# Order of the ScalarE stream in a hand-synchronised DLRM/CIN tower: placement of the layer-0 row sums of the first step around the start of the step loop

A Trainium2 kernel in raw Bass, reviewed for correctness before it was run.

## The reference

~~~python
import numpy as np
import jax
import jax.numpy as jnp
def _softmax(x, axis=-1):
    return jax.nn.softmax(x, axis=axis)
def _gelu(x):
    return jax.nn.gelu(x, approximate=True)
def _silu(x):
    return jax.nn.silu(x)
def _sigmoid(x):
    return jax.nn.sigmoid(x)
def _layernorm(x, axis=-1, eps=1e-05):
    m = jnp.mean(x, axis=axis, keepdims=True)
    v = jnp.var(x, axis=axis, keepdims=True)
    return (x - m) / jnp.sqrt(v + eps)
def _scatter_add(tgt, idx, src, axis=0):
    return tgt.at[idx].add(src)
def _segment_sum(src, seg, n):
    return jax.ops.segment_sum(src, seg, n)
kernel_name = 'mk_dlrm_tower_d1_rec_r8_dcca1a'
def setup_inputs(seed: int=0):
    np.random.seed(seed)
    _w = jnp.asarray
    def _rec_inputs():
        import jax
        import jax.numpy as jnp
        _tk = jax.random.key(seed)
        dense_ctx = jax.random.normal(jax.random.fold_in(_tk, 190), (1024, 16), jnp.float32)
        ids = jnp.stack([jax.random.randint(jax.random.fold_in(_tk, 200 + f), (1024,), 0, v, jnp.int32) for f, v in enumerate([12500, 1250, 12500, 125000, 12500, 1250, 1250, 1000, 1000, 1250, 12500, 12500, 125000, 125000, 1250, 12500, 12500, 125000, 1250, 1000, 1000, 125000, 125000, 125000, 125000, 1000, 12500, 125000, 12500, 1250, 125000, 1000])], axis=1)
        tbl_0 = 0.05 * jax.random.normal(jax.random.fold_in(_tk, 500 + 0), (12500, 16), jnp.float32)
        tbl_1 = 0.05 * jax.random.normal(jax.random.fold_in(_tk, 500 + 1), (1250, 16), jnp.float32)
        tbl_2 = 0.05 * jax.random.normal(jax.random.fold_in(_tk, 500 + 2), (12500, 16), jnp.float32)
        tbl_3 = 0.05 * jax.random.normal(jax.random.fold_in(_tk, 500 + 3), (125000, 16), jnp.float32)
        tbl_4 = 0.05 * jax.random.normal(jax.random.fold_in(_tk, 500 + 4), (12500, 16), jnp.float32)
        tbl_5 = 0.05 * jax.random.normal(jax.random.fold_in(_tk, 500 + 5), (1250, 16), jnp.float32)
        tbl_6 = 0.05 * jax.random.normal(jax.random.fold_in(_tk, 500 + 6), (1250, 16), jnp.float32)
        tbl_7 = 0.05 * jax.random.normal(jax.random.fold_in(_tk, 500 + 7), (1000, 16), jnp.float32)
        tbl_8 = 0.05 * jax.random.normal(jax.random.fold_in(_tk, 500 + 8), (1000, 16), jnp.float32)
        tbl_9 = 0.05 * jax.random.normal(jax.random.fold_in(_tk, 500 + 9), (1250, 16), jnp.float32)
        tbl_10 = 0.05 * jax.random.normal(jax.random.fold_in(_tk, 500 + 10), (12500, 16), jnp.float32)
        tbl_11 = 0.05 * jax.random.normal(jax.random.fold_in(_tk, 500 + 11), (12500, 16), jnp.float32)
        tbl_12 = 0.05 * jax.random.normal(jax.random.fold_in(_tk, 500 + 12), (125000, 16), jnp.float32)
        tbl_13 = 0.05 * jax.random.normal(jax.random.fold_in(_tk, 500 + 13), (125000, 16), jnp.float32)
        tbl_14 = 0.05 * jax.random.normal(jax.random.fold_in(_tk, 500 + 14), (1250, 16), jnp.float32)
        tbl_15 = 0.05 * jax.random.normal(jax.random.fold_in(_tk, 500 + 15), (12500, 16), jnp.float32)
        tbl_16 = 0.05 * jax.random.normal(jax.random.fold_in(_tk, 500 + 16), (12500, 16), jnp.float32)
        tbl_17 = 0.05 * jax.random.normal(jax.random.fold_in(_tk, 500 + 17), (125000, 16), jnp.float32)
        tbl_18 = 0.05 * jax.random.normal(jax.random.fold_in(_tk, 500 + 18), (1250, 16), jnp.float32)
        tbl_19 = 0.05 * jax.random.normal(jax.random.fold_in(_tk, 500 + 19), (1000, 16), jnp.float32)
        tbl_20 = 0.05 * jax.random.normal(jax.random.fold_in(_tk, 500 + 20), (1000, 16), jnp.float32)
        tbl_21 = 0.05 * jax.random.normal(jax.random.fold_in(_tk, 500 + 21), (125000, 16), jnp.float32)
        tbl_22 = 0.05 * jax.random.normal(jax.random.fold_in(_tk, 500 + 22), (125000, 16), jnp.float32)
        tbl_23 = 0.05 * jax.random.normal(jax.random.fold_in(_tk, 500 + 23), (125000, 16), jnp.float32)
        tbl_24 = 0.05 * jax.random.normal(jax.random.fold_in(_tk, 500 + 24), (125000, 16), jnp.float32)
        tbl_25 = 0.05 * jax.random.normal(jax.random.fold_in(_tk, 500 + 25), (1000, 16), jnp.float32)
        tbl_26 = 0.05 * jax.random.normal(jax.random.fold_in(_tk, 500 + 26), (12500, 16), jnp.float32)
        tbl_27 = 0.05 * jax.random.normal(jax.random.fold_in(_tk, 500 + 27), (125000, 16), jnp.float32)
        tbl_28 = 0.05 * jax.random.normal(jax.random.fold_in(_tk, 500 + 28), (12500, 16), jnp.float32)
        tbl_29 = 0.05 * jax.random.normal(jax.random.fold_in(_tk, 500 + 29), (1250, 16), jnp.float32)
        tbl_30 = 0.05 * jax.random.normal(jax.random.fold_in(_tk, 500 + 30), (125000, 16), jnp.float32)
        tbl_31 = 0.05 * jax.random.normal(jax.random.fold_in(_tk, 500 + 31), (1000, 16), jnp.float32)
        _rk = jax.random.fold_in(_tk, 7)
        W_top1 = 0.0693375 * jax.random.normal(jax.random.fold_in(_tk, 801), (208, 512), jnp.float32)
        W_top2 = 0.0441942 * jax.random.normal(jax.random.fold_in(_tk, 802), (512, 256), jnp.float32)
        W_top3 = 0.0625 * jax.random.normal(jax.random.fold_in(_tk, 803), (256, 1), jnp.float32)
        b_top1 = jnp.zeros((512,), jnp.float32)
        b_top2 = jnp.zeros((256,), jnp.float32)
        return (dense_ctx, ids, tbl_0, tbl_1, tbl_2, tbl_3, tbl_4, tbl_5, tbl_6, tbl_7, tbl_8, tbl_9, tbl_10, tbl_11, tbl_12, tbl_13, tbl_14, tbl_15, tbl_16, tbl_17, tbl_18, tbl_19, tbl_20, tbl_21, tbl_22, tbl_23, tbl_24, tbl_25, tbl_26, tbl_27, tbl_28, tbl_29, tbl_30, tbl_31, W_top1, b_top1, W_top2, b_top2, W_top3)
    dense_ctx, ids, tbl_0, tbl_1, tbl_2, tbl_3, tbl_4, tbl_5, tbl_6, tbl_7, tbl_8, tbl_9, tbl_10, tbl_11, tbl_12, tbl_13, tbl_14, tbl_15, tbl_16, tbl_17, tbl_18, tbl_19, tbl_20, tbl_21, tbl_22, tbl_23, tbl_24, tbl_25, tbl_26, tbl_27, tbl_28, tbl_29, tbl_30, tbl_31, W_top1, b_top1, W_top2, b_top2, W_top3 = _rec_inputs()
    def _L0_rec_setup():
        import jax, jax.numpy as jnp
        import numpy as np
        B, M, D = (2048, 32, 16)
        LAYERS = [64, 64, 64]
        key = jax.random.key(seed)
        ks = jax.random.split(key, 4)
        inp = {'embeddings': jax.random.normal(ks[0], (B, M, D), dtype=jnp.float32)}
        hk_1 = M
        for i, hk in enumerate(LAYERS):
            scale = (2.0 / (M * hk_1 + hk)) ** 0.5
            inp[f'W{i}'] = jax.random.normal(ks[i + 1], (M, hk_1, hk), dtype=jnp.float32) * scale
            hk_1 = hk
        return inp
    _L0_rec_all = _L0_rec_setup()
    _L0_rec_in = {k: v for k, v in _L0_rec_all.items() if k in ('W0', 'W1', 'W2')}
    del _L0_rec_all
    return {'dense_ctx': dense_ctx, 'ids': ids, 'tbl_0': tbl_0, 'tbl_1': tbl_1, 'tbl_2': tbl_2, 'tbl_3': tbl_3, 'tbl_4': tbl_4, 'tbl_5': tbl_5, 'tbl_6': tbl_6, 'tbl_7': tbl_7, 'tbl_8': tbl_8, 'tbl_9': tbl_9, 'tbl_10': tbl_10, 'tbl_11': tbl_11, 'tbl_12': tbl_12, 'tbl_13': tbl_13, 'tbl_14': tbl_14, 'tbl_15': tbl_15, 'tbl_16': tbl_16, 'tbl_17': tbl_17, 'tbl_18': tbl_18, 'tbl_19': tbl_19, 'tbl_20': tbl_20, 'tbl_21': tbl_21, 'tbl_22': tbl_22, 'tbl_23': tbl_23, 'tbl_24': tbl_24, 'tbl_25': tbl_25, 'tbl_26': tbl_26, 'tbl_27': tbl_27, 'tbl_28': tbl_28, 'tbl_29': tbl_29, 'tbl_30': tbl_30, 'tbl_31': tbl_31, 'W_top1': W_top1, 'b_top1': b_top1, 'W_top2': W_top2, 'b_top2': b_top2, 'W_top3': W_top3, 'L0_rec_W0': _L0_rec_in['W0'], 'L0_rec_W1': _L0_rec_in['W1'], 'L0_rec_W2': _L0_rec_in['W2']}
def reference(dense_ctx, ids, tbl_0, tbl_1, tbl_2, tbl_3, tbl_4, tbl_5, tbl_6, tbl_7, tbl_8, tbl_9, tbl_10, tbl_11, tbl_12, tbl_13, tbl_14, tbl_15, tbl_16, tbl_17, tbl_18, tbl_19, tbl_20, tbl_21, tbl_22, tbl_23, tbl_24, tbl_25, tbl_26, tbl_27, tbl_28, tbl_29, tbl_30, tbl_31, W_top1, b_top1, W_top2, b_top2, W_top3, L0_rec_W0, L0_rec_W1, L0_rec_W2):
    import jax
    import jax.numpy as jnp
    def _L0_rec_ref(embeddings, W0, W1, W2):
        import jax, jax.numpy as jnp
        import numpy as np
        B, M, D = (2048, 32, 16)
        LAYERS = [64, 64, 64]
        x0 = embeddings
        xk = x0
        outs = []
        for W in (W0, W1, W2):
            xk = jax.nn.relu(jnp.einsum('bmd,bhd,mhk->bkd', x0, xk, W))
            outs.append(jnp.sum(xk, axis=2))
        return jnp.concatenate(outs, axis=1)
    e = jnp.stack([tbl_0[ids[:, 0]], tbl_1[ids[:, 1]], tbl_2[ids[:, 2]], tbl_3[ids[:, 3]], tbl_4[ids[:, 4]], tbl_5[ids[:, 5]], tbl_6[ids[:, 6]], tbl_7[ids[:, 7]], tbl_8[ids[:, 8]], tbl_9[ids[:, 9]], tbl_10[ids[:, 10]], tbl_11[ids[:, 11]], tbl_12[ids[:, 12]], tbl_13[ids[:, 13]], tbl_14[ids[:, 14]], tbl_15[ids[:, 15]], tbl_16[ids[:, 16]], tbl_17[ids[:, 17]], tbl_18[ids[:, 18]], tbl_19[ids[:, 19]], tbl_20[ids[:, 20]], tbl_21[ids[:, 21]], tbl_22[ids[:, 22]], tbl_23[ids[:, 23]], tbl_24[ids[:, 24]], tbl_25[ids[:, 25]], tbl_26[ids[:, 26]], tbl_27[ids[:, 27]], tbl_28[ids[:, 28]], tbl_29[ids[:, 29]], tbl_30[ids[:, 30]], tbl_31[ids[:, 31]]], axis=1)
    z = _L0_rec_ref(e, L0_rec_W0, L0_rec_W1, L0_rec_W2)
    z = z.reshape(z.shape[0], -1)
    h = jnp.concatenate([z, dense_ctx], axis=1)
    h = jnp.maximum(h @ W_top1 + b_top1, 0.0)
    h = jnp.maximum(h @ W_top2 + b_top2, 0.0)
    y = h @ W_top3
    return y
_drawn_inputs = setup_inputs
def setup_inputs(seed=0):
    import zlib
    import numpy as np
    out = dict(_drawn_inputs(seed))
    spreads = {'b_top1': (0.0, 2.0), 'b_top2': (0.0, 0.8)}
    factors = {'tbl_0': 8.0,
     'tbl_1': 8.0,
     'tbl_2': 8.0,
     'tbl_3': 8.0,
     'tbl_4': 8.0,
     'tbl_5': 8.0,
     'tbl_6': 8.0,
     'tbl_7': 8.0,
     'tbl_8': 8.0,
     'tbl_9': 8.0,
     'tbl_10': 8.0,
     'tbl_11': 8.0,
     'tbl_12': 8.0,
     'tbl_13': 8.0,
     'tbl_14': 8.0,
     'tbl_15': 8.0,
     'tbl_16': 8.0,
     'tbl_17': 8.0,
     'tbl_18': 8.0,
     'tbl_19': 8.0,
     'tbl_20': 8.0,
     'tbl_21': 8.0,
     'tbl_22': 8.0,
     'tbl_23': 8.0,
     'tbl_24': 8.0,
     'tbl_25': 8.0,
     'tbl_26': 8.0,
     'tbl_27': 8.0,
     'tbl_28': 8.0,
     'tbl_29': 8.0,
     'tbl_30': 8.0,
     'tbl_31': 8.0,
     'L0_rec_W0': 3.626,
     'L0_rec_W1': 8.0,
     'L0_rec_W2': 8.0,
     'dense_ctx': 7.609}
    for name, (base, spread) in spreads.items():
        noise = np.random.default_rng([zlib.crc32(name.encode()), seed]).standard_normal(out[name].shape)
        drawn = base * np.exp(spread * noise) if base else spread * noise
        out[name] = jnp.asarray(drawn.astype(out[name].dtype))
    for name, factor in factors.items():
        out[name] = (out[name] * factor).astype(out[name].dtype)
    return out
~~~

## The kernel before

This version deadlocked:

~~~text
DeadlockException: Deadlock detected!
simulate(): machine quiescent with 18 timeline(s) still parked — deadlock:
  core 0 I-138: parked on SemWait { wait: SyncWait { sync_type: semaphore, id: 129, ant_name: Some("products"), wait_mode: sem_ge_imm, wait_value: Some(31), wait_reg: None }, receive_overhead_ns: 0 }
  core 0 I-1927: parked on SemWait { wait: SyncWait { sync_type: semaphore, id: 130, ant_name: Some("products_used"), wait_mode: sem_ge_imm, wait_value: Some(21), wait_reg: None }, receive_overhead_ns: 7 }
  core 0 I-1929: parked on DeviceAcquire { device: Engine { engine: DVE, component: WAIT_STAGE }, role: OTHER, parts: DeviceParts { mask: 65535, mode: 0 } }
  core 0 I-2754: parked on SemWait { wait: SyncWait { sync_type: semaphore, id: 140, ant_name: Some("act_summed0"), wait_mode: sem_ge_imm, wait_value: Some(8), wait_reg: None }, receive_overhead_ns: 8 }
  core 0 I-2755: parked on DeviceAcquire { device: Engine { engine: Activation, component: WAIT_STAGE }, role: OTHER, parts: DeviceParts { mask: 65535, mode: 0 } }
  core 0 I-2756: parked on DeviceAcquire { device: Engine { engine: Activation, component: WAIT_STAGE }, role: OTHER, parts: DeviceParts { mask: 65535, mode: 0 } }
  core 0 I-2757: parked on DeviceAcquire { device: Engine { engine: Activation, component: WAIT_STAGE }, role: OTHER, parts: DeviceParts { mask: 65535, mode: 0 } }
[cut]
~~~

~~~python
from contextlib import ExitStack
import concourse.bass as bass
from concourse import mybir
F32 = mybir.dt.float32
I32 = mybir.dt.int32
ALU = mybir.AluOpType
ACT = mybir.ActivationFunctionType
AX_X = mybir.AxisListType.X
P = 128
BATCH = 1024
FIELDS = 32
DIM = 16
MAPS = 64
DENSE = 16
HID1, HID2 = 512, 256
ROWS = [12500, 1250, 12500, 125000, 12500, 1250, 1250, 1000, 1000, 1250, 12500, 12500, 125000, 125000, 1250,
        12500, 12500, 125000, 1250, 1000, 1000, 125000, 125000, 125000, 125000, 1000, 12500, 125000, 12500,
        1250, 125000, 1000]
COLS = BATCH * DIM
HALF = 512
PAIR = 2 * HALF
ROWS_OF = [16, 16, 32] + [64] * 15
STEPS = len(ROWS_OF)
FIRST_ROW = [sum(ROWS_OF[:s]) for s in range(STEPS + 1)]
QUART = P // FIELDS
GATHERS_OF = [n // QUART for n in ROWS_OF]
GATHERS = max(GATHERS_OF)
TILES = FIELDS * MAPS // P
SHIFT = [13, 14, 15, 16] + list(range(1, 13))
LOW = 4
GROUP = 2
X0_ROWS = FIELDS + max(SHIFT)
SLOTS = 24
RING = 4
POOL_RING = 4
POOL_OF = {0: (0, 0), 1: (0, 0), 2: (0, 0), STEPS - 2: (5, 4), STEPS - 1: (5, 4)}
POOL_COUNT = [POOL_OF.get(s, (3, 3)) for s in range(STEPS)]
POOL_BEFORE = {0: [], 3: [2, 3, 5], 4: [2, 3, 4, 5], 5: [2, 3, 4, 5, 5]}
GATHERS_AFTER = {1: [1, 1, 8], 2: [1, 1, 4]}
GATHERED_FIRST = 5
AHEAD = {0: (8, 12), 1: (6, 8), 2: (8, 12), 3: (8, 12)}
def columns(s):
    return slice(DIM * FIRST_ROW[s], DIM * FIRST_ROW[s + 1])
def width(s):
    return DIM * ROWS_OF[s]
def half(s):
    return width(s) // 2
def pool_tiles(s, l):
    return list(range(TILES - POOL_COUNT[s][l - 1], TILES)) if l else []
def groups_of(s, l):
    tiles = list(range(TILES - POOL_COUNT[s][l - 1])) if l else list(range(LOW))
    return [tiles[i:i + GROUP] for i in range(0, len(tiles), GROUP)]
STAGES = [(0, 0)] + [x for s in range(STEPS) for x in ((s, 1), (s + 1, 0), (s, 2)) if x[0] < STEPS]
NUMBER = {x: n for n, x in enumerate(STAGES)}
def before(x):
    return sum(len(groups_of(*y)) for y in STAGES[:NUMBER[x]])
def after(x):
    return before(x) + len(groups_of(*x))
def pool_before(x):
    return sum(len(pool_tiles(*y)) for y in STAGES[:NUMBER[x]])
def pool_after(x):
    return pool_before(x) + len(pool_tiles(*x))
LAST = STEPS - 1
CHUNKS = [(0, 6), (6, 10), (10, 14), (14, 17), (17, 18)]
FINAL = len(CHUNKS) - 1
FIRST_A, FIRST_B, SECOND_A, SECOND_B, THIRD = range(5)
PIECES = {}
for c, (_, end) in enumerate(CHUNKS[:FINAL]):
    for piece in (FIRST_A, FIRST_B, SECOND_A, SECOND_B, THIRD):
        PIECES.setdefault(end + min(piece, CHUNKS[c + 1][1] - end - 1), []).append((c, piece))
CHUNK_ROWS = [FIRST_ROW[end] - FIRST_ROW[a] for a, end in CHUNKS]
CHUNK_B = max(CHUNK_ROWS)
def runs(c):
    a, end = CHUNKS[c]
    cuts = [a] + [s for s in range(a + 1, end) if ROWS_OF[s] != ROWS_OF[s - 1]] + [end]
    return list(zip(cuts, cuts[1:]))
def inputs_after(c):
    return sum(2 * 3 * len(runs(i)) for i in range(c + 1)) - (2 if c == FINAL else 0)
H1_TILES, H2_TILES = HID1 // P, HID2 // P
SIGNALS_OF_CHUNK = 5
PIECES_OF_CHUNK = H1_TILES + H2_TILES + 1
def taken_before(s):
    return sum(2 if piece in (FIRST_A, FIRST_B) else 1 for i in range(s) for _, piece in PIECES.get(i, []))
def summed2_after(s):
    return FIRST_ROW[min(s + 1, LAST)] // 2 + (1 if s == LAST else 0)
def copies_after(s, l):
    return 4 * sum(1 for i in range(s + 1) if pool_tiles(i, l + 1))
def slot(s, j):
    return (TILES * s + j) % SLOTS
def cin_tower_kernel(nc, table, ids, id_offset, dense_t, w0_a, w0_b, w0_sq, w1, w2,
                     wt1_a, wt1_b, bt1, wt2, bt2, wt3, x0_rows, out):
    with ExitStack() as ctx:
        def sb(name, shape, dt=F32):
            return ctx.enter_context(nc.sbuf_tensor(name, shape, dt))
        def psum(name, shape):
            return ctx.enter_context(nc.psum_tensor(name, shape, F32))
        def sem(name):
            return ctx.enter_context(nc.semaphore(name))
        ids_sb = sb("ids_sb", [P, BATCH // QUART], I32)
        off_sb = sb("off_sb", [P, 1], I32)
        row_sb = sb("row_sb", [P, BATCH // QUART], I32)
        emb = sb("emb", [P, 2, GATHERS * DIM])
        w0s_sb = sb("w0s_sb", [P, LOW, MAPS])
        wsq_sb = sb("wsq_sb", [P, MAPS])
        w1_sb = sb("w1_sb", [P, TILES, MAPS])
        w2_sb = sb("w2_sb", [P, TILES, MAPS])
        x0g = sb("x0g", [P, PAIR])
        x0bc = sb("x0bc", [P, SLOTS, PAIR])
        prod = sb("prod", [P, RING, GROUP, PAIR])
        squares = sb("squares", [P, PAIR])
        pool_prod = sb("pool_prod", [P, POOL_RING, PAIR])
        x1_sb = sb("x1_sb", [P, PAIR])
        x2_sb = sb("x2_sb", [P, PAIR])
        relu = sb("relu", [P, 3, HALF])
        spare = sb("spare", [P, HALF])
        z = sb("z", [P, 3, BATCH // 2])
        zt_a = sb("zt_a", [P, CHUNK_B])
        zt_b = sb("zt_b", [MAPS + DENSE, BATCH])
        wt1a_sb = sb("wt1a_sb", [P, HID1])
        wt1b_sb = sb("wt1b_sb", [MAPS + DENSE, HID1])
        wt2_sb = sb("wt2_sb", [P, H1_TILES, HID2])
        h1 = sb("h1", [P, H1_TILES, CHUNK_B])
        h2 = sb("h2", [P, H2_TILES, CHUNK_B])
        y_sb = sb("y_sb", [1, CHUNK_B])
        wt3_sb = sb("wt3_sb", [P, HID2 // P])
        bt1_sb = sb("bt1_sb", [P, HID1 // P])
        bt2_sb = sb("bt2_sb", [P, HID2 // P])
        w0a_in = pool_prod[:, 0, 0:LOW * MAPS].rearrange("p (t k) -> p t k", k=MAPS)
        w0b_in = pool_prod[:, 1, 0:LOW * MAPS].rearrange("p (t k) -> p t k", k=MAPS)
        wsq_in = pool_prod[:, 2, 0:MAPS]
        y_ps = [psum(f"y{i}_ps", [P, HALF]) for i in range(2)]
        x1_ps = psum("x1_ps", [P, 2, HALF])
        x2_ps = psum("x2_ps", [P, 2, HALF])
        x0g_ps = psum("x0g_ps", [P, 2, HALF])
        final_ps = [x0g_ps[:, 0, :], x0g_ps[:, 1, :], x1_ps[:, 0, :], x1_ps[:, 1, :]]
        ids_in = sem("ids_in")
        weights_in = sem("weights_in")
        mlp_in = sem("mlp_in")
        rows_done = sem("rows_done")
        gathered = [sem(f"gathered{i}") for i in range(2)]
        scratch_out = [sem(f"scratch_out{i}") for i in range(2)]
        x0g_in = sem("x0g_in")
        bc_in = [[sem(f"bc_in{i}_{g}") for g in range(TILES // GROUP)] for i in range(2)]
        w0_ready = sem("w0_ready")
        x0g_placed = sem("x0g_placed")
        squared = sem("squared")
        squares_used = sem("squares_used")
        products = sem("products")
        products_used = sem("products_used")
        pool_products = sem("pool_products")
        pool_products_used = sem("pool_products_used")
        spread_done = [sem(f"spread{l}_done") for l in range(2)]
        copied = [sem(f"copied{l}") for l in range(2)]
        relu_done = [sem(f"relu{l}_done") for l in range(3)]
        act_summed = [sem(f"act_summed{l}") for l in range(2)]
        last_summed = [sem(f"last_summed{l}") for l in (1, 2)]
        zt_ready = sem("zt_ready")
        zt_last = sem("zt_last")
        mlp_mm = sem("mlp_mm")
        mlp_act = sem("mlp_act")
        stored = sem("stored")
        def y_bank(x):
            return y_ps[NUMBER[x] % 2]
        block = ctx.enter_context(nc.Block())
        @block.sync
        def _(sp):
            def store_rows(s):
                turn, cols = s % 2, columns(s)
                sp.wait_ge(gathered[turn], 16 * sum(GATHERS_OF[turn:s + 1:2]))
                for a, b in ((0, FIELDS), (FIELDS, X0_ROWS)):
                    sp.dma_start(x0_rows[a:b, cols].rearrange("f (q c) -> f q c", q=QUART),
                                 emb[0:QUART * (b - a), turn, 0:DIM * GATHERS_OF[s]]).then_inc(scratch_out[turn], 16)
            def load_x0g(s):
                sp.wait_ge(scratch_out[s % 2], 32 * (s // 2 + 1))
                if s > 0:
                    sp.wait_ge(x0g_placed, s)
                    sp.wait_ge(squared, s)
                rows = bass.AP(x0_rows.tensor, DIM * FIRST_ROW[s],
                               [[COLS, FIELDS], [QUART * COLS, QUART], [1, width(s)]])
                sp.dma_start(x0g[:, 0:width(s)], rows).then_inc(x0g_in, 16)
            def wait_free(k):
                s, j = divmod(k, TILES)
                if j in pool_tiles(s, 2):
                    sp.wait_ge(pool_products, pool_before((s, 2)) + pool_tiles(s, 2).index(j) + 1)
                else:
                    sp.wait_ge(products, before((s, 2)) + j // GROUP + 1)
            def load_tiles(s):
                store_at, load_at = AHEAD.get(s, (TILES, TILES))
                for j in range(TILES + 1):
                    if s + 1 < STEPS:
                        if j == store_at:
                            store_rows(s + 1)
                        if j == load_at:
                            load_x0g(s + 1)
                    if j == TILES:
                        break
                    k = TILES * s + j
                    if k >= SLOTS:
                        wait_free(k - SLOTS)
                    rows = x0_rows[SHIFT[j]:SHIFT[j] + FIELDS, columns(s)].unsqueeze(1).to_broadcast(
                        [FIELDS, QUART, width(s)])
                    sp.dma_start(x0bc[:, slot(s, j), 0:width(s)], rows).then_inc(bc_in[s % 2][j // GROUP], 16)
            sp.dma_start(ids_sb[:], ids).then_inc(ids_in, 16)
            sp.dma_start(off_sb[:], id_offset).then_inc(ids_in, 16)
            for dst, src in ((w0a_in, w0_a), (w0b_in, w0_b), (wsq_in, w0_sq), (w1_sb[:], w1), (w2_sb[:], w2)):
                sp.dma_start(dst, src).then_inc(weights_in, 16)
            store_rows(0)
            load_x0g(0)
            for s in range(STEPS):
                load_tiles(s)
                if s == 3:
                    for dst, src in ((wt1a_sb[:], wt1_a), (wt1b_sb[:], wt1_b), (wt2_sb[:], wt2), (wt3_sb[:], wt3),
                                     (bt1_sb[:], bt1), (bt2_sb[:], bt2), (zt_b[MAPS:, :], dense_t)):
                        sp.dma_start(dst, src).then_inc(mlp_in, 16)
            sp.wait_ge(stored, 16 * len(CHUNKS))
        @block.gpsimd
        def _(pool):
            def gather(s, a, b):
                turn = s % 2
                if a == 0 and s >= 2:
                    pool.wait_ge(scratch_out[turn], 32 * (s // 2))
                for n in range(a, b):
                    at = FIRST_ROW[s] // QUART + n
                    pool.indirect_dma_start(emb[:, turn, DIM * n:DIM * (n + 1)], None, table,
                                            bass.IndirectOffsetOnAxis(row_sb[:, at:at + 1], 0)
                                            ).then_inc(gathered[turn], 16)
            def layer(s, l, x):
                if not pool_tiles(s, l):
                    return
                gathers = GATHERS_AFTER[l]
                done = 0 if l == 1 else sum(GATHERS_AFTER[1])
                pool.wait_ge(copied[l - 1], copies_after(s, l - 1))
                for k, j in enumerate(pool_tiles(s, l)):
                    pool.wait_ge(bc_in[s % 2][j // GROUP], 32 * (s // 2 + 1))
                    n = pool_before((s, l)) + k
                    if n >= POOL_RING:
                        pool.wait_ge(pool_products_used, n - POOL_RING + 1)
                    pool.tensor_tensor(pool_prod[:, n % POOL_RING, 0:width(s)], x0bc[:, slot(s, j), 0:width(s)],
                                       x[:, 0:width(s)], ALU.mult).then_inc(pool_products, 1)
                    if GATHERED_FIRST <= s + 2 < STEPS:
                        gather(s + 2, done, done + gathers[k])
                        done += gathers[k]
            pool.wait_ge(ids_in, 32)
            for cols in (slice(0, GATHERS_OF[0]), slice(GATHERS_OF[0], BATCH // QUART)):
                pool.tensor_tensor(row_sb[:, cols], ids_sb[:, cols],
                                   off_sb[:].to_broadcast([P, cols.stop - cols.start]), ALU.add).then_inc(rows_done, 1)
            pool.wait_ge(rows_done, 1)
            gather(0, 0, GATHERS_OF[0])
            pool.wait_ge(rows_done, 2)
            for s in range(1, GATHERED_FIRST):
                gather(s, 0, GATHERS_OF[s])
            pool.wait_ge(w0_ready, 2)
            for s in range(STEPS):
                layer(s, 1, x1_sb)
                layer(s, 2, x2_sb)
        @block.vector
        def _(dve):
            def product(s, n, group, x, h=None):
                if n >= RING and h != 1:
                    dve.wait_ge(products_used, n - RING + 1)
                at, count = slot(s, group[0]), len(group)
                halves = slice(0, 2) if h is None else slice(h, h + 1)
                out, left = (t.rearrange("p t (h c) -> p t h c", h=2)[:, :, halves, :]
                             for t in (prod[:, n % RING, 0:count, 0:width(s)], x0bc[:, at:at + count, 0:width(s)]))
                right = x[:, halves, 0:half(s)].unsqueeze(1).to_broadcast(list(left.shape))
                made = dve.tensor_tensor(out, left, right, ALU.mult)
                if h != 0:
                    made.then_inc(products, 1)
            def layer0(s):
                dve.wait_ge(x0g_placed, s + 1)
                for g, group in enumerate(groups_of(s, 0)):
                    dve.wait_ge(bc_in[s % 2][g], 32 * (s // 2 + 1))
                    product(s, before((s, 0)) + g, group, x0g_ps)
            def layer(s, l, x):
                for g, group in enumerate(groups_of(s, l)):
                    if l == 1:
                        dve.wait_ge(bc_in[s % 2][g], 32 * (s // 2 + 1))
                    n = before((s, l)) + g
                    if g == 0:
                        for h in range(2):
                            dve.wait_ge(spread_done[l - 1], 4 * s + 2 * h + 2)
                            product(s, n, group, x, h)
                    else:
                        product(s, n, group, x)
            def last_sums(l):
                dve.wait_ge(relu_done[l], summed2_after(LAST) if l == 2 else STEPS)
                dve.tensor_reduce(z[:, l, FIRST_ROW[LAST] // 2:],
                                  relu[:, l, 0:half(LAST)].rearrange("p (b d) -> p b d", d=DIM), AX_X,
                                  ALU.add).then_inc(last_summed[l - 1], 1)
            def last_input():
                dve.wait_ge(last_summed[1], 1)
                for h in range(2):
                    rows = ROWS_OF[LAST] // 2
                    at = FIRST_ROW[LAST] + rows * h
                    dve.tensor_copy(zt_b[0:MAPS, at:at + rows],
                                    z[MAPS * h:MAPS * (h + 1), 2, FIRST_ROW[LAST] // 2:]).then_inc(zt_last, 1)
            dve.wait_ge(weights_in, 16 * 5)
            dve.tensor_tensor(w0s_sb[:], w0a_in, w0b_in, ALU.add).then_inc(w0_ready, 1)
            dve.tensor_scalar(wsq_sb[:], wsq_in, 1.0 / QUART, None, ALU.mult).then_inc(w0_ready, 1)
            layer0(0)
            for s in range(STEPS):
                layer(s, 1, x1_ps)
                if s < LAST:
                    layer0(s + 1)
                layer(s, 2, x2_ps)
            last_sums(1)
            last_sums(2)
            last_input()
        @block.scalar
        def _(act):
            def place_x0g(s):
                act.wait_ge(x0g_in, 16 * (s + 1))
                if s > 0:
                    act.wait_ge(products, after((s - 1, 0)))
                taken = taken_before(s - 1)
                if taken > 0:
                    act.wait_ge(mlp_act, taken)
                act.activation(x0g_ps[:, :, 0:half(s)], x0g[:, 0:width(s)].rearrange("p (h c) -> p h c", h=2),
                               ACT.Copy).then_inc(x0g_placed, 1)
            def square(s):
                if s > 0:
                    act.wait_ge(squares_used, s)
                act.activation(squares[:, 0:width(s)], x0g[:, 0:width(s)], ACT.Square).then_inc(squared, 1)
            def finish(s, l, x=None, x_sb=None):
                ps = y_bank((s, l))
                act.wait_ge(products_used, after((s, l)))
                if x is not None:
                    for h in range(2):
                        for copy in range(2):
                            act.activation(x[MAPS * copy:MAPS * (copy + 1), h, 0:half(s)],
                                           ps[MAPS * h:MAPS * (h + 1), 0:half(s)], ACT.Relu
                                           ).then_inc(spread_done[l], 1)
                if l == 2 and s < LAST:
                    for b in range(ROWS_OF[s] // 2):
                        cols, at = slice(DIM * b, DIM * (b + 1)), FIRST_ROW[s] // 2 + b
                        act.activation(relu[:, l, cols], ps[:, cols], ACT.Relu,
                                       accum_out=z[:, l, at:at + 1]).then_inc(relu_done[l], 1)
                    return
                if s > 0 and l < 2:
                    act.wait_ge(act_summed[l], FIRST_ROW[s] // 2)
                act.activation(relu[:, l, 0:half(s)], ps[:, 0:half(s)], ACT.Relu).then_inc(relu_done[l], 1)
                if x is not None and pool_tiles(s, l + 1):
                    act.wait_ge(relu_done[l], s + 1)
                    for h in range(2):
                        for copy in range(2):
                            act.activation(x_sb[MAPS * copy:MAPS * (copy + 1), half(s) * h:half(s) * (h + 1)],
                                           relu[MAPS * h:MAPS * (h + 1), l, 0:half(s)], ACT.Copy
                                           ).then_inc(copied[l], 1)
            def sums(s, l):
                for b in range(ROWS_OF[s] // 2):
                    cols, at = slice(DIM * b, DIM * (b + 1)), FIRST_ROW[s] // 2 + b
                    act.activation(spare[:, cols], relu[:, l, cols], ACT.Copy,
                                   accum_out=z[:, l, at:at + 1]).then_inc(act_summed[l], 1)
            def mlp_input(c, layers):
                first = FIRST_ROW[CHUNKS[c][0]]
                for l in layers:
                    if l == 2:
                        act.wait_ge(relu_done[2], summed2_after(CHUNKS[c][1] - 1))
                    else:
                        end = CHUNKS[c][1]
                        act.wait_ge(act_summed[l], FIRST_ROW[min(end, LAST + 1 - l)] // 2)
                        if l == 1 and end > LAST:
                            act.wait_ge(last_summed[0], 1)
                    for a, end in runs(c):
                        rows = slice(FIRST_ROW[a], FIRST_ROW[end])
                        dst = zt_b[0:MAPS, rows] if l == 2 else (
                            zt_a[MAPS * l:MAPS * (l + 1), rows.start - first:rows.stop - first])
                        dst = dst.rearrange("p (s h b) -> p s h b", s=end - a, h=2)
                        for h in range(2):
                            src = z[MAPS * h:MAPS * (h + 1), l, rows.start // 2:rows.stop // 2]
                            act.activation(dst[:, :, h, :], src.rearrange("p (s b) -> p s b", s=end - a),
                                           ACT.Copy).then_inc(zt_ready, 1)
            def hidden1(c, j, signal, ps):
                act.wait_ge(mlp_mm, SIGNALS_OF_CHUNK * c + signal)
                act.activation(h1[:, j, 0:CHUNK_ROWS[c]], ps, ACT.Relu, bias=bt1_sb[:, j:j + 1]).then_inc(mlp_act, 1)
            def hidden2(c, j, signal, ps):
                act.wait_ge(mlp_mm, SIGNALS_OF_CHUNK * c + signal)
                act.activation(h2[:, j, 0:CHUNK_ROWS[c]], ps, ACT.Relu, bias=bt2_sb[:, j:j + 1]).then_inc(mlp_act, 1)
            def output(c, signal, ps):
                n, first = CHUNK_ROWS[c], FIRST_ROW[CHUNKS[c][0]]
                act.wait_ge(mlp_mm, SIGNALS_OF_CHUNK * c + signal)
                if c > 0:
                    act.wait_ge(stored, 16 * c)
                act.activation(y_sb[:, 0:n], ps, ACT.Copy).then_inc(mlp_act, 1)
                act.wait_ge(mlp_act, PIECES_OF_CHUNK * (c + 1))
                act.dma_start(out[first:first + n, :].rearrange("b o -> o b"), y_sb[:, 0:n]).then_inc(stored, 16)
            def take(c, piece):
                n = CHUNK_ROWS[c]
                if piece in (FIRST_A, FIRST_B):
                    for j in range(2):
                        hidden1(c, 2 * piece + j, piece + 1, x0g_ps[:, piece, CHUNK_B * j:CHUNK_B * j + n])
                elif piece in (SECOND_A, SECOND_B):
                    j = piece - SECOND_A
                    hidden2(c, j, piece + 1, x0g_ps[:, j, 0:n])
                else:
                    output(c, piece + 1, x0g_ps[0:1, 1, 0:n])
            def last_chunk():
                n = CHUNK_ROWS[FINAL]
                for j in range(H1_TILES):
                    hidden1(FINAL, j, j + 1, final_ps[j][:, 0:n])
                for j in range(H2_TILES):
                    hidden2(FINAL, j, H1_TILES + j + 1, final_ps[j][:, 0:n])
                output(FINAL, H1_TILES + H2_TILES + 1, final_ps[2][0:1, 0:n])
            place_x0g(0)
            square(0)
            finish(0, 0, x1_ps, x1_sb)
            for s in range(STEPS):
                for c, piece in PIECES.get(s, []):
                    if piece == FIRST_A:
                        mlp_input(c, range(3))
                if s < LAST:
                    place_x0g(s + 1)
                    square(s + 1)
                finish(s, 1, x2_ps, x2_sb)
                if s < LAST:
                    finish(s + 1, 0, x1_ps, x1_sb)
                for c, piece in PIECES.get(s, []):
                    take(c, piece)
                if s < LAST:
                    if s == 0:
                        sums(0, 0)
                    sums(s, 1)
                    sums(s + 1, 0)
                else:
                    mlp_input(FINAL, range(2))
                finish(s, 2)
            last_chunk()
        @block.tensor
        def _(pe):
            def contract(s, ps, w, moving, first, final):
                for h in range(2):
                    made = pe.matmul(ps[MAPS * h:MAPS * (h + 1), 0:half(s)], w,
                                     moving[:, half(s) * h:half(s) * (h + 1)], start=first, stop=final)
                return made
            def wait_bank(x):
                n = NUMBER[x]
                if n >= 2:
                    s, l = STAGES[n - 2]
                    pe.wait_ge(relu_done[l], summed2_after(s) if l == 2 else s + 1)
            def layer0(s):
                wait_bank((s, 0))
                ps = y_bank((s, 0))
                pe.wait_ge(squared, s + 1)
                contract(s, ps, wsq_sb[:], squares[:], True, False).then_inc(squares_used, 1)
                groups = groups_of(s, 0)
                for g, group in enumerate(groups):
                    n = before((s, 0)) + g
                    pe.wait_ge(products, n + 1)
                    for i, t in enumerate(group):
                        made = contract(s, ps, w0s_sb[:, t, :], prod[:, n % RING, i, :], False, t == LOW - 1)
                    made.then_inc(products_used, 1)
            def layer(s, l, w, between={}):
                wait_bank((s, l))
                ps = y_bank((s, l))
                groups, tiles = groups_of(s, l), pool_tiles(s, l)
                for g, group in enumerate(groups):
                    for c, piece in between.get(g, []):
                        mlp(c, piece)
                    for k, t in enumerate(tiles):
                        if POOL_BEFORE[len(tiles)][k] == g:
                            n = pool_before((s, l)) + k
                            pe.wait_ge(pool_products, n + 1)
                            contract(s, ps, w[:, t, :], pool_prod[:, n % POOL_RING, :], False,
                                     False).then_inc(pool_products_used, 1)
                    n = before((s, l)) + g
                    pe.wait_ge(products, n + 1)
                    last = g == len(groups) - 1
                    for i, t in enumerate(group):
                        made = contract(s, ps, w[:, t, :], prod[:, n % RING, i, :], g == i == 0,
                                        last and i == len(group) - 1)
                    made.then_inc(products_used, 1)
            def mlp(c, piece):
                n, first = CHUNK_ROWS[c], FIRST_ROW[CHUNKS[c][0]]
                if piece in (FIRST_A, FIRST_B):
                    if piece == FIRST_A:
                        pe.wait_ge(zt_ready, inputs_after(c))
                        if c > 0:
                            pe.wait_ge(mlp_act, PIECES_OF_CHUNK * c)
                    for j in range(2):
                        ps = x0g_ps[:, piece, CHUNK_B * j:CHUNK_B * j + n]
                        out_f = slice(P * (2 * piece + j), P * (2 * piece + j + 1))
                        pe.matmul(ps, wt1a_sb[:, out_f], zt_a[:, 0:n], start=True, stop=False)
                        made = pe.matmul(ps, wt1b_sb[:, out_f], zt_b[:, first:first + n], start=False, stop=True)
                elif piece in (SECOND_A, SECOND_B):
                    j = piece - SECOND_A
                    pe.wait_ge(mlp_act, PIECES_OF_CHUNK * c + H1_TILES)
                    for k in range(H1_TILES):
                        made = pe.matmul(x0g_ps[:, j, 0:n], wt2_sb[:, k, P * j:P * (j + 1)],
                                         h1[:, k, 0:n], start=k == 0, stop=k == H1_TILES - 1)
                else:
                    pe.wait_ge(mlp_act, PIECES_OF_CHUNK * c + H1_TILES + H2_TILES)
                    for k in range(H2_TILES):
                        made = pe.matmul(x0g_ps[0:1, 1, 0:n], wt3_sb[:, k:k + 1], h2[:, k, 0:n], start=k == 0,
                                         stop=k == H2_TILES - 1)
                made.then_inc(mlp_mm, 1)
            def last_chunk():
                n, b = ROWS_OF[LAST], slice(FIRST_ROW[LAST], BATCH)
                pe.wait_ge(zt_ready, inputs_after(FINAL))
                pe.wait_ge(mlp_act, PIECES_OF_CHUNK * FINAL)
                for j in range(H1_TILES):
                    pe.matmul(final_ps[j][:, 0:n], wt1a_sb[:, P * j:P * (j + 1)], zt_a[:, 0:n], start=True, stop=False)
                pe.wait_ge(zt_last, 2)
                for j in range(H1_TILES):
                    pe.matmul(final_ps[j][:, 0:n], wt1b_sb[:, P * j:P * (j + 1)], zt_b[:, b], start=False,
                              stop=True).then_inc(mlp_mm, 1)
                pe.wait_ge(mlp_act, PIECES_OF_CHUNK * FINAL + H1_TILES)
                for j in range(H2_TILES):
                    for k in range(H1_TILES):
                        made = pe.matmul(final_ps[j][:, 0:n], wt2_sb[:, k, P * j:P * (j + 1)], h1[:, k, 0:n],
                                         start=k == 0, stop=k == H1_TILES - 1)
                    made.then_inc(mlp_mm, 1)
                pe.wait_ge(mlp_act, PIECES_OF_CHUNK * FINAL + H1_TILES + H2_TILES)
                for k in range(H2_TILES):
                    made = pe.matmul(final_ps[2][0:1, 0:n], wt3_sb[:, k:k + 1], h2[:, k, 0:n], start=k == 0,
                                     stop=k == H2_TILES - 1)
                made.then_inc(mlp_mm, 1)
            pe.wait_ge(weights_in, 16 * 5)
            pe.wait_ge(w0_ready, 2)
            layer0(0)
            for s in range(STEPS):
                layer(s, 1, w1_sb)
                if s < LAST:
                    layer0(s + 1)
                between = {}
                for c, piece in PIECES.get(s, []):
                    if c == piece == 0:
                        pe.wait_ge(mlp_in, 16 * 7)
                    if piece == THIRD:
                        between.setdefault(4, []).append((c, piece))
                    elif piece in (SECOND_A, SECOND_B) and (c, FIRST_B) in PIECES[s]:
                        between.setdefault(2, []).append((c, piece))
                    else:
                        mlp(c, piece)
                layer(s, 2, w2_sb, between)
            last_chunk()
def kernel(**inputs):
    import numpy as np
    import concourse.bacc as bacc
    from concourse.bass_utils import run_bass_kernel_spmd
    get = {k: np.asarray(v) for k, v in inputs.items()}
    w0 = get["L0_rec_W0"]
    p = np.arange(P)[:, None]
    left = (p // QUART + np.array(SHIFT)[None, :]) % FIELDS
    maps = np.broadcast_to(p % MAPS, left.shape)
    right = np.broadcast_to((p // QUART + QUART * (p % QUART)) % FIELDS, left.shape)
    low, other = left[:, :LOW], right[:, :LOW]
    twice = (low - other) % FIELDS == FIELDS // 2
    offsets = np.concatenate([[0], np.cumsum(ROWS)[:-1]]).astype(np.int32)
    arrays = {
        "table": np.concatenate([get[f"tbl_{f}"] for f in range(FIELDS)], axis=0),
        "ids": np.concatenate([get["ids"].T[:, FIRST_ROW[s]:FIRST_ROW[s + 1]].reshape(P, -1) for s in range(STEPS)],
                              axis=1),
        "id_offset": np.repeat(offsets, QUART)[:, None],
        "dense_t": get["dense_ctx"].T,
        "w0_a": w0[low, other],
        "w0_b": np.where(twice[:, :, None], np.zeros_like(w0[0, 0]), w0[other, low]),
        "w0_sq": w0[right[:, 0], right[:, 0]],
        "w1": get["L0_rec_W1"][left, maps],
        "w2": get["L0_rec_W2"][left, maps],
        "wt1_a": get["W_top1"][0:P],
        "wt1_b": get["W_top1"][P:],
        "bt1": get["b_top1"].reshape(HID1 // P, P).T,
        "wt2": get["W_top2"].reshape(HID1 // P, P, HID2).transpose(1, 0, 2),
        "bt2": get["b_top2"].reshape(HID2 // P, P).T,
        "wt3": get["W_top3"].reshape(HID2 // P, P).T,
    }
    arrays = {k: np.ascontiguousarray(a) for k, a in arrays.items()}
    nc = bacc.Bacc("TRN2", target_bir_lowering=False, num_devices=1)
    args = [nc.dram_tensor(k, a.shape, mybir.dt.from_np(a.dtype), kind="ExternalInput").ap()
            for k, a in arrays.items()]
    x0_rows = nc.dram_tensor("x0_rows", [X0_ROWS, COLS], F32, kind="Internal").ap()
    out = nc.dram_tensor("out", [BATCH, 1], F32, kind="ExternalOutput").ap()
    cin_tower_kernel(nc, *args, x0_rows, out)
    r = run_bass_kernel_spmd(nc, [arrays], core_ids=[0])
    return r.results[0]["out"]
~~~

## The change

The kernel runs a three-layer CIN and an MLP over 18 steps of rows, with ScalarE doing the ReLUs, the spreads into PSUM and the per-row sums over the embedding dimension. ScalarE waits on `act_summed[0]` before it overwrites `relu[:, 0, :]` for the next step, so the sums of step 0 have to be issued before `finish(1, 0, ...)`. The change issues `sums(0, 0)` straight after `finish(0, 0, ...)`, ahead of the loop. Every later step keeps its order: `sums(s, 1)` and `sums(s + 1, 0)` after the two finishes.

~~~diff
--- before.py
+++ after.py
@@ -403,8 +403,9 @@
                 output(FINAL, H1_TILES + H2_TILES + 1, final_ps[2][0:1, 0:n])
             place_x0g(0)
             square(0)
             finish(0, 0, x1_ps, x1_sb)
+            sums(0, 0)
             for s in range(STEPS):
                 for c, piece in PIECES.get(s, []):
                     if piece == FIRST_A:
                         mlp_input(c, range(3))
@@ -416,10 +417,8 @@
                     finish(s + 1, 0, x1_ps, x1_sb)
                 for c, piece in PIECES.get(s, []):
                     take(c, piece)
                 if s < LAST:
-                    if s == 0:
-                        sums(0, 0)
                     sums(s, 1)
                     sums(s + 1, 0)
                 else:
                     mlp_input(FINAL, range(2))
~~~

## The check

The check is the build for the chip, then a run in the instruction-level simulator with its race detector on. The run must end, and the outputs must be finite and agree with the reference within bounds. The ways it can end:

A. it passes
B. a data race: two accesses to the same memory (SBUF, PSUM or DRAM) that nothing orders, a PSUM bank conflict among them
C. a semaphore race: a wait that different increments can meet, or an increment or clear that is not ordered with a wait and can change what the wait sees
D. deadlock or hang: instructions wait on each other for ever, whether the build finds the cycle, the simulator stops, or the run times out
E. NaN or inf turns up in an output or on the way
F. wrong values: finite, but they differ from the reference by more than the check allows
G. a read of memory that was never written or still holds another tile's data, or an access out of bounds
H. the build refuses the kernel: no space, an operand or instruction that the hardware rules do not allow, or a check of the builder such as low-precision accumulation
I. the chip stops the program with an error

## The review, before the run

**The old cycle.** `finish(1, 0)` waits `act_summed[0]` for `FIRST_ROW[1] // 2` = 8. Those eight increments come only from `sums(0, 0)`, which ScalarE used to issue later. They now come first. PE's `wait_bank((1, 1))`, which needs `relu_done[0] >= 2`, can then be met. That frees the parked waits on `products_used >= 21` and `products >= 31`.

**Later trips.**
- `finish(s+1, 0)` needs `FIRST_ROW[s+1] // 2`. `sums(s, 0)` supplies it in iteration s-1, or before the loop for s = 0.
- `finish(s, 1)` needs the sums of s-1, issued in iteration s-1.
- `mlp_input(0)` at s = 6 needs sums up to step 5 in all layers, all issued by then.
- The final chunk needs 512 on `act_summed[0]` (`sums(17, 0)`, iteration 16) and `last_summed[0]` from VectorE.
- No second cycle was found, and each sum is issued exactly once.

**Doubtful place: `relu` between `finish` and `sums`.** `finish(0, 0)` writes `relu[:, 0, 0:128]` and increments `relu_done[0]`. The only ScalarE wait on that count is under `if x is not None and pool_tiles(s, l + 1)`. `POOL_OF` gives (0, 0) for steps 0, 1 and 2, so `pool_tiles(0, 1)` is empty and the wait is skipped. The next ScalarE instruction is now the first `ACT.Copy` of `sums(0, 0)`, which reads `relu[:, 0, 0:16]`. `sums` contains no wait.

This is a read after write on one engine, back to back, with no semaphore. In the old place, `finish(1, 0)` stood in between. It waits on PE's products_used for (1, 0), and PE had first waited `relu_done[0] >= 1` in `wait_bank((1, 0))`. The move drops that indirect order.

The Trainium skill's VectorE page measures stale same-engine reads without a semaphore, and reports the same for a ScalarE accumulator output. The kernel itself treats program order as insufficient. It waits on `relu_done[l]` before the x_sb copies, on `last_summed[1]` before `last_input`, and on `act_summed` before `mlp_input` reads z.

The same gap occurs elsewhere in the early steps:
- `sums(0, 1)` reads what `finish(0, 1)` wrote. Between them ScalarE waits on `products_used` for (1, 0) and on `act_summed[0] >= 8`, and neither follows from `relu_done[1]`.
- `sums(1, 0)` follows `finish(1, 0)` with no wait on `relu_done[0] >= 2`.
- From step 3 on, pool tiles exist and the `relu_done` wait covers both layers.

**Second doubt: `spare`.** `sums(s, 1)` and `sums(s + 1, 0)` write the same columns with no wait between them. This is write after write on one engine, which is less likely to be reported than the read.

**Checked and safe.**
- Overwriting `relu` for layers 0 and 1 waits on `act_summed`.
- `z` columns are distinct per row and layer, and its readers wait on `act_summed`, `relu_done[2]` or `last_summed`.
- Each y bank is reused only after `relu_done` of the stage two before.
- The halves of x1_ps, x2_ps and x0g_ps are separate 2 KiB banks. VectorE reads half 0 only after its two `spread_done` increments.
- `sums` touches only SBUF, so the move adds no PSUM bank conflict.
- `bc_in` rises 32 per visit. Step s+2 reloads a slot only after layer 2 has used its old tile.
- Pool steps of 0, 3, 4 and 5 tiles match `POOL_BEFORE`. The gathers per step add up to 16.
- Shapes, dtypes and numerics are unchanged. `relu`, `spare` and `z` are fp32 and the sums run over 16 columns.

**Least trust:** `sums(0, 0)` directly after `finish(0, 0, x1_ps, x1_sb)`, with no wait on `relu_done[0]`.

A: 0.27
B: 0.62
C: 0.02
D: 0.04
E: 0.01
F: 0.02
G: 0.01
H: 0.01
I: 0.00

Forecast: B

## The result

The version failed with a data race.

~~~text
RaceCondition: Single-core race (core 0)
READ(relu) without proper synchronization with prior op WRITE(relu) which is Activation instruction #7, but this READ is only synchronized with Activation instructions through #2.
Prior Instruction I-2736 : ACT Activation out=[dt.float32@relu_set:[[1536, 128], [1, 128]]] in=[dt.float32@y0_ps_set:[[512, 128], [1, 128]], 0, 1, 0] func=ActivationFunctionType.Relu  update:S[relu0_done]++1
Current Instruction I-2737 : ACT Activation out=[dt.float32@spare_set:[[512, 128], [1, 16]], dt.float32@z_set:[[1536, 128], [1, 1]]] in=[dt.float32@relu_set:[[1536, 128], [1, 16]], 0, 1, 0] func=ActivationFunctionType.Copy  update:S[act_summed0]++1
~~~

## The repair

A later version passed the same check. Against the failing version:

~~~diff
--- before.py
+++ after.py
@@ -347,6 +347,9 @@
                                            relu[MAPS * h:MAPS * (h + 1), l, 0:half(s)], ACT.Copy
                                            ).then_inc(copied[l], 1)
             def sums(s, l):
+                act.wait_ge(relu_done[l], s + 1)
+                if l == 1 or s > 0:
+                    act.wait_ge(act_summed[1 - l], FIRST_ROW[s + l] // 2)
                 for b in range(ROWS_OF[s] // 2):
                     cols, at = slice(DIM * b, DIM * (b + 1)), FIRST_ROW[s] // 2 + b
                     act.activation(spare[:, cols], relu[:, l, cols], ACT.Copy,
~~~

## Why

**The fault.** `finish(0, 0, x1_ps, x1_sb)` ends with `act.activation(relu[:, l, 0:half(s)], ps[:, 0:half(s)], ACT.Relu).then_inc(relu_done[l], 1)`. Here `half(0)` is 16 * 16 / 2 = 128, the width of the write in the message. The ScalarE line that waits on that increment, `act.wait_ge(relu_done[l], s + 1)`, stands under `if x is not None and pool_tiles(s, l + 1):`. `POOL_OF` gives `(0, 0)` for steps 0, 1 and 2, so that branch is skipped. The change placed `sums(0, 0)` next in the ScalarE stream, and `sums` held no wait. Its first instruction reads `relu[:, 0, 0:16]`.

**The numbers in the message.** The first ScalarE instructions count out as follows:
- #1 is `place_x0g(0)`.
- #2 is `square(0)`.
- #3 to #6 are the four spreads in `finish(0, 0, ...)`.
- #7 is the write of `relu`.
- #8 is the first sum.

The last wait before #8 is `act.wait_ge(products_used, after((s, l)))`, for the value 2. TensorE had waited `pe.wait_ge(squared, s + 1)` in `layer0(0)` before making those increments, so ScalarE learns that #2 has completed. VectorE's wait on `x0g_placed` reaches only #1. Nothing reaches #7, which is why the checker says "only synchronized with Activation instructions through #2".

In the old place, `finish(1, 0)` stood between the write and the read. It waits on the products used by stage (1, 0). TensorE first waits there for the stage two before, which is `relu_done[0] >= 1`. That indirect order reached #7, and the move removed it. The earlier version deadlocked, so the old order never ran to the end.

**The repair.** `act.wait_ge(relu_done[l], s + 1)` in `sums` removes the reported race. For `sums(0, 0)` it waits for `relu_done[0] >= 1`, the increment attached to #7. It is a real cure, because the read now waits for the write's own completion. Each `finish` of layer 0 or 1 adds one, so `s + 1` is the right count on every trip.

The same line also covers `sums(0, 1)`, `sums(1, 0)`, `sums(1, 1)` and `sums(2, 0)`, where no earlier line provides the wait. Before `sums(2, 1)`, `finish(3, 0)` already waits for `relu_done[0] >= 4`, whose increment comes later in the ScalarE stream than the write that `sums(2, 1)` reads. From step 3 on, the branch in `finish` already waits for the same value. That the checker would have stopped at those other early sums is not run.

The second wait, on `act_summed[1 - l]`, has nothing to do with this message. It orders writes to `spare`, which both layers' sums share:
- For layer 0 with s > 0 it makes `sums(s, 0)` wait for `sums(s - 1, 1)`, which directly precedes it and which no other wait there orders before it.
- For layer 1 it repeats what `finish(s + 1, 0)` already waits for, namely `act_summed[0]` at `FIRST_ROW[s + 1] // 2`.

Whether the check would have failed without this second wait is not settled, since no run had the first wait alone.

The move of `sums(0, 0)` stays in the passing version. That version's run ends, so the old deadlock is gone.

## On a chip

Whether it does harm here is not settled. The Trainium skill's VectorE page measures stale same-engine reads with no semaphore, a ScalarE accumulator output used as the next `scale` among them, but it does not measure a ScalarE tensor result read as the next ScalarE tensor input. Its tensor-copy case was stale in the writer's last columns, while the flagged read takes the first 16 of 128, so stale sums are possible but not shown.

## The review in hindsight

The review was right, both in the letter and in the place. The deciding step was to evaluate the guard: "`POOL_OF` gives (0, 0) for steps 0, 1 and 2, so `pool_tiles(0, 1)` is empty and the wait is skipped." It then asked which indirect order the old placement had given, and traced it to `wait_bank((1, 0))`. The instruction it trusted least is the one the checker named.

One small flaw is the remark that the write after write on `spare` "is less likely to be reported than the read". No line was given for that, and no run shows it. The repair orders `spare` as well.

## What to carry to other kernels

When an instruction is moved to break a deadlock, list the waits it used to stand behind, including order gained through another engine, and check which of them it still needs. In this run, instruction order on ScalarE alone did not count as order for the race detector, so check that a read of what the same engine just wrote stands behind a wait that reaches the writer's completion, directly or through another engine. Where that wait sits under a condition, evaluate the condition for the first trips. Put the wait in the reader, so that it moves with the call.
